# A change to a kernel

A Trainium2 kernel in raw Bass. Each change is traced through the code before it is run; then its result is given, and at the end why.

## The inputs

From the reference program:

~~~python
kernel_name = 'mk_gnn_preln_d1_gnn_r8_4a04e2'
_drawn_inputs = setup_inputs
def setup_inputs(seed: int=0):
    np.random.seed(seed)
    _w = jnp.asarray
    def _rec_inputs():
        import jax
        import jax.numpy as jnp
        _gk = jax.random.key(seed)
        x = -0.0003713 + 1 * jax.random.normal(jax.random.fold_in(_gk, 1), (12500, 128), jnp.float32)
        src = jax.random.randint(jax.random.fold_in(_gk, 2), (200000,), 0, 12500, jnp.int32)
        dst = jnp.minimum((12500 * jax.random.uniform(jax.random.fold_in(_gk, 3), (200000,)) ** 2.0).astype(jnp.int32), 99999)
        _o = jnp.argsort(dst, stable=True)
        src = src[_o]
        dst = dst[_o]
        edge_type_4 = jax.random.randint(jax.random.fold_in(_gk, 12), (200000,), 0, 4, jnp.int32)
        return (x, src, dst, edge_type_4)
    x, src, dst, edge_type_4 = _rec_inputs()
    def _L0_gnn_setup():
        import jax, jax.numpy as jnp
        import numpy as np
        N_NODES = 12500
        N_EDGES = 75000
        IN_FEATS = 128
        OUT_FEATS = 128
        N_ETYPES = 4
        key = jax.random.key(seed)
        k_x, k_ei, k_et, k_w, k_b = jax.random.split(key, 5)
        x = jax.random.normal(k_x, (N_NODES, IN_FEATS), dtype=jnp.float32)
        edge_index = jax.random.randint(k_ei, (2, N_EDGES), 0, N_NODES, dtype=jnp.int64)
        edge_types = jax.random.randint(k_et, (N_EDGES,), 0, N_ETYPES, dtype=jnp.int64)
        W = jax.random.normal(k_w, (N_ETYPES, IN_FEATS, OUT_FEATS), dtype=jnp.float32) * (1.0 / np.sqrt(IN_FEATS))
        b = jax.random.normal(k_b, (N_ETYPES, OUT_FEATS), dtype=jnp.float32) * 0.01
        return {'x': x, 'edge_index': edge_index, 'edge_types': edge_types, 'W': W, 'b': b}
    _L0_gnn_all = _L0_gnn_setup()
    _L0_gnn_in = {k: v for k, v in _L0_gnn_all.items() if k in ('W', 'b')}
    del _L0_gnn_all
    return {'x': x, 'src': src, 'dst': dst, 'edge_type_4': edge_type_4, 'L0_gnn_W': _L0_gnn_in['W'], 'L0_gnn_b': _L0_gnn_in['b']}
def setup_inputs(seed=0):
    import zlib
    import numpy as np
    out = dict(_drawn_inputs(seed))
    spreads = {}
    factors = {'L0_gnn_b': 2.754}
    for name, (base, spread) in spreads.items():
        noise = np.random.default_rng([zlib.crc32(name.encode()), seed]).standard_normal(out[name].shape)
        drawn = base * np.exp(spread * noise) if base else spread * noise
        out[name] = jnp.asarray(drawn.astype(out[name].dtype))
    for name, factor in factors.items():
        out[name] = (out[name] * factor).astype(out[name].dtype)
    return out
~~~

## The kernel

This version passes the check below.

~~~python
import concourse.bass as bass
import numpy as np
from concourse import mybir
F32 = mybir.dt.float32
I32 = mybir.dt.int32
ALU = mybir.AluOpType
ACT = mybir.ActivationFunctionType
AX = mybir.AxisListType
P = 128
EPS = 1e-5
SB_TILES = 8
SLOTS = 5
BANKS = 4
LAG = 3
EARLY_SBS = 15
EARLY_ROUNDS = 2
NARROW_ROUNDS = 2
GROUP = 14
STATS_STEPS = 7
LATE_ROUNDS = 2
STORE = 4
Y_SLOTS = 7
EARLY_LEAD = 8
DIRECT = 1
def gnn_program(nc, x, src, dst, etype, w, b, out, table):
    n_nodes, d = x.shape
    n_edges = src.shape[0]
    n_types = w.shape[0]
    ydim = n_types * d
    node_tiles = -(-n_nodes // P)
    full_node_tiles = n_nodes // P
    node_tail = n_nodes - full_node_tiles * P
    edge_tiles = -(-n_edges // P)
    full_edge_tiles = n_edges // P
    edge_tail = n_edges - full_edge_tiles * P
    groups = node_tiles // GROUP
    full_chunks = full_edge_tiles // P
    tail_rows = full_edge_tiles - full_chunks * P
    chunks = 2 * groups
    sb_per_chunk = P // SB_TILES
    full_sbs = edge_tiles // SB_TILES
    last_tiles = edge_tiles - full_sbs * SB_TILES
    rounds = (full_sbs - EARLY_SBS) // SLOTS
    early_tiles = EARLY_SBS * SB_TILES
    pad_dst = node_tiles * P - 1
    type_step = P
    late_sb = full_sbs - LATE_ROUNDS * SLOTS
    stores = -(-node_tiles // STORE)
    assert d == P and n_types * P == 512 and node_tiles % GROUP == 0 and GROUP % Y_SLOTS == 0 and GROUP % 2 == 0
    assert BANKS == LAG + 1 and SLOTS > LAG
    assert rounds * SLOTS + EARLY_SBS == full_sbs and last_tiles and edge_tail and node_tail
    assert full_node_tiles % GROUP == GROUP - 1 and full_chunks < chunks and early_tiles <= P and pad_dst >= n_nodes and node_tiles < type_step
    assert (stores - 1) * STORE < full_node_tiles
    def sb(name, shape, dt=F32):
        return nc.alloc_sbuf_tensor(name, shape, dt)
    def ps(name, shape):
        return nc.alloc_psum_tensor(name, shape, F32)
    def sem(name):
        return nc.alloc_semaphore(name)
    assert EARLY_SBS * EARLY_ROUNDS < rounds - LATE_ROUNDS and d == P
    acc = sb("acc", [P, node_tiles + 1, d])
    table_row = sb("table_row", [P, chunks, P], I32)
    dst_col = sb("dst_col", [P, chunks, P])
    ident = sb("ident", [P, P])
    node_iota = sb("node_iota", [P, P])
    scaled_iota = sb("scaled_iota", [P, P])
    own_tile = sb("own_tile", [P, P])
    next_tile = sb("next_tile", [P, P])
    cut = sb("cut", [1, 4], I32)
    src_direct = sb("src_direct", [P, DIRECT], I32)
    key_iota = sb("key_iota", [P, n_types, P])
    w_sb = sb("w_sb", [d, n_types, d])
    eps = sb("eps", [P, 1])
    lists = sb("lists", [P, 3 * chunks, P], I32)
    src_rows = lists[:, 0:chunks, :]
    type_rows = lists[:, chunks:2 * chunks, :]
    dst_rows = lists[:, 2 * chunks:3 * chunks, :]
    early_f = sb("early_f", [P, 2, P])
    lohi = sb("lohi", [P, 2, chunks])
    lohi_sb = sb("lohi_sb", [chunks, 2, sb_per_chunk], I32)
    ranges_by_chunk = sb("ranges_by_chunk", [chunks, sb_per_chunk, 4], I32)
    ranges = sb("ranges", [1, chunks, sb_per_chunk * 4], I32)
    sbs = chunks * sb_per_chunk
    assert SLOTS * SB_TILES <= 3 * chunks
    bias = sb("bias", [P, ydim])
    stats = sb("stats", [P, GROUP, 6])
    mean_var = sb("mean_var", [P, GROUP, 2])
    std = sb("std", [P, groups, GROUP])
    rstd = sb("rstd", [P, groups, GROUP])
    shift = sb("shift", [P, groups, GROUP])
    h = sb("h", [P, 2, d])
    h_t = sb("h_t", [P, 2, P])
    stage = sb("stage", [P, Y_SLOTS * ydim + 4 * P])
    y = stage[:, 0:Y_SLOTS * ydim].rearrange("p (k f) -> p k f", f=ydim)
    index_f = stage[:, Y_SLOTS * ydim:Y_SLOTS * ydim + 4 * P].rearrange("p (m n) -> p m n", n=P)
    src_col = sb("src_col", [P, early_tiles], I32)
    type_col = sb("type_col", [P, early_tiles])
    key_col = sb("key_col", [P, early_tiles])
    early_x = sb("early_x", [P, early_tiles, d])
    flat_early = early_x[:, :, :].rearrange("p t f -> p (t f)")
    freed = NARROW_ROUNDS * SB_TILES
    e_stats = sb("e_stats", [P, SB_TILES, 6])
    e_mean_var = sb("e_mean_var", [P, SB_TILES, 2])
    e_std = sb("e_std", [P, SB_TILES])
    e_rstd = sb("e_rstd", [P, SB_TILES])
    e_shift = sb("e_shift", [P, SB_TILES])
    y_flat = stage[:, 0:Y_SLOTS * ydim]
    e_h = stage[:, 0:SB_TILES * d].rearrange("p (t f) -> p t f", f=d)
    key_end = SB_TILES * d + 4 * ydim
    key_onehot = stage[:, SB_TILES * d:key_end].rearrange("p (u t f) -> p u t f", u=2, t=2)
    late_keys = flat_early[:, 0:freed * d].rearrange("p (u t f) -> p u t f", u=2, t=2)
    key_homes = [key_onehot[:, 0, :, :], key_onehot[:, 1, :, :], late_keys[:, 0, :, :], late_keys[:, 1, :, :]]
    assert len(key_homes) == SB_TILES // 2 and freed * d == 4 * ydim
    early_onehot = stage[:, key_end:key_end + SB_TILES * P].rearrange("p (t n) -> p t n", n=P)
    assert key_end + SB_TILES * P <= Y_SLOTS * ydim + 4 * P
    type_mask = sb("type_mask", [P, SB_TILES, P])
    h_sums = bias[:, :].rearrange("f (t n) -> f t n", n=P)
    edge_counts = sb("edge_counts", [P, P])
    b_rows = sb("b_rows", [P, d])
    own_messages = sb("messages", [P, SLOTS - 1, SB_TILES, d])
    own_onehot = sb("onehot", [P, SB_TILES, P])
    shared = [lists[:, k * SB_TILES:(k + 1) * SB_TILES, :].bitcast(F32) for k in range(SLOTS)]
    messages = [own_messages[:, k, :, :] for k in range(SLOTS - 1)] + [shared[SLOTS - 1]]
    onehots = [own_onehot[:, :, :]] + shared[0:SLOTS - 1]
    ps_y = ps("ps_y", [P, 2, 512])
    ps_sum = ps("ps_sum", [P, BANKS, 512])
    ps_t = ps_sum[:, BANKS - 2:BANKS, :]
    ps_i = ps("ps_i", [P, 4, P])
    ps_node = ps("ps_node", [P, P])
    ps_mark = ps_y[0:1, 1, ydim - 1:ydim]
    release = ident[:, :].bitcast(mybir.dt.bfloat16)
    ps_key = ps_i[:, :, :].rearrange("p t n -> p (t n)")
    loaded_src0 = sem("loaded_src0")
    loaded_first = sem("loaded_first")
    loaded_direct = sem("loaded_direct")
    loaded_edges = sem("loaded_edges")
    loaded_w = sem("loaded_w")
    loaded_b = sem("loaded_b")
    loaded_x = [sem(f"loaded_x{g}") for g in range(2)]
    loaded_x_rest = sem("loaded_x_rest")
    loaded_x_tail = sem("loaded_x_tail")
    consts = sem("consts")
    own_steps = sem("own_steps")
    pads_set = sem("pads_set")
    dve_consts = sem("dve_consts")
    iotas_in_psum = sem("iotas_in_psum")
    early_f_ready = sem("early_f_ready")
    early_transposed = sem("early_transposed")
    early_cols = sem("early_cols")
    index_f_ready = sem("index_f_ready")
    lohi_ready = sem("lohi_ready")
    index_transposed = sem("index_transposed")
    index_cols = sem("index_cols")
    lohi_transposed = sem("lohi_transposed")
    ranges_made = sem("ranges_made")
    ranges_ready = sem("ranges_ready")
    places_made = sem("places_made")
    key_places_made = sem("key_places_made")
    cut_steps = sem("cut_steps")
    cut_ready = sem("cut_ready")
    settled = sem("settled")
    masks = sem("masks")
    mask_cleared = sem("mask_cleared")
    last_window_added = sem("last_window_added")
    windows_summed = sem("windows_summed")
    stats_taken = sem("stats_taken")
    mean_var_ready = sem("mean_var_ready")
    std_ready = sem("std_ready")
    rstd_ready = sem("rstd_ready")
    norm_ready = sem("norm_ready")
    h_ready = sem("h_ready")
    h_transposed = sem("h_transposed")
    h_t_ready = sem("h_t_ready")
    y_done = sem("y_done")
    y_ready = sem("y_ready")
    y_stored = [sem(f"y_stored{k}") for k in range(Y_SLOTS)]
    slot_free = [sem(f"slot_free{k}") for k in range(SLOTS)]
    gathered = [sem(f"gathered{k}") for k in range(SLOTS)]
    early_gathered = sem("early_gathered")
    e_rows_ready = sem("e_rows_ready")
    stage_free = sem("stage_free")
    e_stats_taken = sem("e_stats_taken")
    e_mean_var_ready = sem("e_mean_var_ready")
    e_std_ready = sem("e_std_ready")
    e_rstd_ready = sem("e_rstd_ready")
    e_norm_ready = sem("e_norm_ready")
    e_h_ready = sem("e_h_ready")
    e_mask_ready = sem("e_mask_ready")
    e_used = sem("e_used")
    key_onehot_ready = sem("key_onehot_ready")
    key_onehot_free = sem("key_onehot_free")
    h_sums_ready = sem("h_sums_ready")
    onehot_ready = sem("onehot_ready")
    pair_done = sem("pair_done")
    pair_added = sem("pair_added")
    stored = sem("stored")
    flat_ranges = ranges[:, :, :].rearrange("p c s -> p (c s)")
    flat_rows = table_row[:, :, :].rearrange("p c t -> p (c t)")
    flat_dst = dst_col[:, :, :].rearrange("p c t -> p (c t)")
    flat_acc = acc[:, :, :].rearrange("p n f -> p (n f)")
    flat_shift = shift[:, :, :].rearrange("p g n -> p (g n)")
    flat_rstd = rstd[:, :, :].rearrange("p g n -> p (g n)")
    w_flat = w_sb[:, :, :].rearrange("i t o -> i (t o)")
    table_rows = table.rearrange("n (t f) -> (n t) f", f=d)
    chunk_edges = P * P
    max_pairs = full_sbs * node_tiles + node_tiles
    def wait(eng, signal, value):
        if not isinstance(value, int) or value > 0:
            eng.wait_ge(signal, value)
    def load_windows(eng, s):
        reg = eng.alloc_register(f"{eng.engine.name}_windows_{nc.next_id()}")
        eng.reg_load([reg], flat_ranges[0:1, bass.ds(s * 4 + 3, 1)])
        return eng.snap(reg, min_val=1, max_val=node_tiles), [reg]
    def counter(eng, name, start=0):
        reg = eng.alloc_register(f"{eng.engine.name}_{name}")
        eng.reg_mov(reg, start)
        return reg, lambda: eng.snap(reg, min_val=start, max_val=max_pairs + start)
    def groups_of(eng, group):
        group(0, False)
        with eng.Fori(1, groups - 1) as g:
            group(g, False)
        group(groups - 1, True)
    with nc.Block() as block:
        @block.sync
        def _(sp):
            lists = ((src_rows, src), (type_rows, etype), (dst_rows, dst))
            def load_chunks(rows, dram, a, z, signal):
                sp.dma_start(rows[:, a:z, :], dram[a * chunk_edges:z * chunk_edges].rearrange("(c r e) -> r c e", r=P, e=P)
                             ).then_inc(signal, 16)
            load_chunks(src_rows, src, 0, 1, loaded_src0)
            load_chunks(src_rows, src, 1, 2, loaded_first)
            for rows, dram in lists[1:]:
                load_chunks(rows, dram, 0, 2, loaded_first)
            sp.wait_ge(pads_set, 3)
            for rows, dram in lists:
                load_chunks(rows, dram, 2, full_chunks, loaded_edges)
                at = full_chunks * chunk_edges
                sp.dma_start(rows[0:tail_rows, full_chunks, :],
                             dram[at:at + tail_rows * P].rearrange("(r e) -> r e", e=P)).then_inc(loaded_edges, 16)
                at += tail_rows * P
                sp.dma_start(rows[tail_rows:tail_rows + 1, full_chunks, 0:edge_tail],
                             dram[at:at + edge_tail].rearrange("(r e) -> r e", r=1)).then_inc(loaded_edges, 16)
            def sp_group(g, tiles):
                if tiles:
                    wait(sp, loaded_x_rest, g * 16)
                    at = (g + 2) * GROUP
                    sp.dma_start(flat_acc[:, bass.ds(at * d, tiles * d)].rearrange("p (n f) -> p n f", f=d),
                                 x[bass.ds(at * P, tiles * P), :].rearrange("(n p) f -> p n f", p=P)).then_inc(loaded_x_rest, 16)
                for i in range(GROUP):
                    n = g * GROUP + i
                    sp.wait_ge(y_ready, n + 3)
                    sp.dma_start(table[bass.ds(n * P, P), :], y[:, i % Y_SLOTS, :]).then_inc(y_stored[i % Y_SLOTS], 16)
            sp_group(0, GROUP)
            with sp.Fori(1, groups - 3) as g:
                sp_group(g, GROUP)
            sp_group(groups - 3, full_node_tiles % GROUP)
            with sp.Fori(groups - 2, groups) as g:
                sp_group(g, 0)
            sp.wait_ge(ranges_made, 1)
            sp.dma_start(ranges[:, :, :], ranges_by_chunk[:, :, :].rearrange("c s k -> c (s k)")).then_inc(ranges_ready, 16)
            with sp.Fori(0, stores - 1) as c:
                sp.wait_ge(settled, c + 3)
                sp.dma_start(out[bass.ds(c * (STORE * P), STORE * P), :].rearrange("(n p) f -> p n f", p=P),
                             flat_acc[:, bass.ds(c * (STORE * d), STORE * d)].rearrange("p (n f) -> p n f", f=d)).then_inc(stored, 16)
            sp.wait_ge(stored, (stores + 1) * 16)
        @block.gpsimd
        def _(pool):
            pool.memset(ident[:, :], 0.0).then_inc(consts, 1)
            pool.wait_ge(consts, 1)
            pool.affine_select(out=ident[:, :], in_=ident[:, :], compare_op=ALU.not_equal, fill=1.0,
                               base=0, pattern=[[-1, P]], channel_multiplier=1).then_inc(consts, 1)
            pool.iota(node_iota[:, :], pattern=[[1, P]], base=0, channel_multiplier=0,
                      allow_small_or_imprecise_dtypes=True).then_inc(consts, 1)
            pool.iota(key_iota[:, :, :], pattern=[[type_step * P, n_types], [1, P]], base=0, channel_multiplier=0,
                      allow_small_or_imprecise_dtypes=True).then_inc(consts, 1)
            pool.memset(own_tile[:, :], 1.0).then_inc(consts, 1)
            pool.wait_ge(consts, 5)
            pool.affine_select(out=own_tile[:, :], in_=own_tile[:, :], compare_op=ALU.is_ge, fill=0.0,
                               base=0, pattern=[[-1, P]], channel_multiplier=1).then_inc(consts, 1)
            pool.wait_ge(loaded_direct, 16)
            for t in range(DIRECT):
                pool.indirect_dma_start(early_x[:, t, :], None, x,
                                        bass.IndirectOffsetOnAxis(ap=src_direct[:, t:t + 1], axis=0)).then_inc(early_gathered, 16)
            pool.wait_ge(early_cols, 1)
            for t in range(DIRECT, early_tiles):
                products = t * node_tiles // early_tiles - EARLY_LEAD
                if products > 0:
                    pool.wait_ge(y_done, products + 2)
                pool.indirect_dma_start(early_x[:, t, :], None, x,
                                        bass.IndirectOffsetOnAxis(ap=src_col[:, t:t + 1], axis=0)).then_inc(early_gathered, 16)
            for k in range(Y_SLOTS):
                pool.wait_ge(y_stored[k], 16 * node_tiles // Y_SLOTS)
            pool.wait_ge(index_cols, groups + 1)
            pool.wait_ge(lohi_ready, 2 * groups)
            def gather(i, k, tiles=SB_TILES):
                wait(pool, slot_free[k], i)
                at = (EARLY_SBS + i * SLOTS + k) * SB_TILES
                for t in range(tiles):
                    rows = edge_tail if at + t == full_edge_tiles else P
                    pool.indirect_dma_start(
                        messages[k][0:rows, t, :], None, table_rows,
                        bass.IndirectOffsetOnAxis(ap=flat_rows[0:rows, at + t:at + t + 1], axis=0)).then_inc(gathered[k], 16)
            for i in range(rounds):
                for k in range(SLOTS):
                    gather(i, k)
            gather(rounds, 0, last_tiles)
        @block.scalar
        def _(act):
            def load_x(a, z, signal):
                act.dma_start(acc[:, a:z, :], x[a * P:z * P, :].rearrange("(n p) f -> p n f", p=P)).then_inc(signal, 16)
            act.dma_start(src_direct[:, :], src[0:DIRECT * P].rearrange("(p t) -> p t", t=DIRECT)).then_inc(loaded_direct, 16)
            load_x(0, GROUP, loaded_x[0])
            act.dma_start(w_sb[:, :, :], w.rearrange("t i o -> i t o")).then_inc(loaded_w, 16)
            act.dma_start(bias[:, :], b.rearrange("(a t) o -> a (t o)", a=1).broadcast_to([P, ydim])).then_inc(loaded_w, 16)
            load_x(GROUP, 2 * GROUP, loaded_x[1])
            act.wait_ge(dve_consts, 3)
            act.dma_start(acc[0:node_tail, full_node_tiles, :], x[full_node_tiles * P:n_nodes, :]).then_inc(loaded_x_tail, 16)
            act.dma_start(b_rows[0:n_types, :], b).then_inc(loaded_b, 16)
            def make_std(g):
                act.wait_ge(mean_var_ready, (g + 1) * GROUP)
                nc.scalar.activation(std[:, g, :] if isinstance(g, int) else std[:, bass.ds(g, 1), :].rearrange("p a n -> p (a n)"),
                                     mean_var[:, :, 1], ACT.Sqrt,
                                     bias=eps[:, 0:1]).then_inc(std_ready, 1)
            def make_h(n, k):
                act.wait_ge(h_transposed, n)
                nc.scalar.activation(h[:, k, :], flat_acc[:, bass.ds(n * d, d)], ACT.Relu,
                                     bias=flat_shift[:, bass.ds(n, 1)],
                                     scale=flat_rstd[:, bass.ds(n, 1)]).then_inc(h_ready, 1)
            def index_columns(g):
                act.wait_ge(index_transposed, (g + 1) * 4)
                nc.scalar.copy(table_row[:, bass.ds(g * 2, 2), :], ps_i[:, 0:2, :])
                nc.scalar.copy(dst_col[:, bass.ds(g * 2, 2), :], ps_i[:, 2:4, :]).then_inc(index_cols, 1)
            make_std(0)
            act.wait_ge(norm_ready, 1)
            nc.scalar.activation(h[:, 0, :], acc[:, 0, :], ACT.Relu, bias=flat_shift[:, 0:1],
                                 scale=flat_rstd[:, 0:1]).then_inc(h_ready, 1)
            def act_group(g, last):
                for i in range(GROUP):
                    n = g * GROUP + i
                    if i < GROUP - 1:
                        make_h(n + 1, (i + 1) % 2)
                    elif not last:
                        act.wait_ge(norm_ready, g + 2)
                        make_h(n + 1, (i + 1) % 2)
                    act.wait_ge(h_transposed, n + 2)
                    act.wait_ge(y_done, n + 1)
                    nc.scalar.copy(h_t[:, i % 2, :], ps_t[:, i % 2, 0:P]).then_inc(h_t_ready, 1)
                    if i == STATS_STEPS + 2 and not last:
                        make_std(g + 1)
                index_columns(g)
            groups_of(act, act_group)
            act.wait_ge(stage_free, 1)
            act.wait_ge(ranges_ready, 16)
            pair_reg, pair = counter(act, "early_pair")
            with act.Fori(0, EARLY_SBS) as i:
                act.wait_ge(e_used, i + 1)
                nc.scalar.copy(e_h[:, :, :].rearrange("p t f -> p (t f)"),
                               flat_early[:, bass.ds(i * (SB_TILES * d), SB_TILES * d)]).then_inc(e_rows_ready, 1)
                act.wait_ge(e_mean_var_ready, (i + 1) * SB_TILES)
                nc.scalar.activation(e_std[:, :], e_mean_var[:, :, 1], ACT.Sqrt, bias=eps[:, 0:1]).then_inc(e_std_ready, 1)
                act.wait_ge(e_norm_ready, i + 1)
                for t in range(SB_TILES):
                    nc.scalar.activation(e_h[:, t, :], e_h[:, t, :], ACT.Relu,
                                         bias=e_shift[:, t:t + 1], scale=e_rstd[:, t:t + 1]).then_inc(e_h_ready, 1)
                windows, regs = load_windows(act, i)
                with act.Fori(0, windows):
                    p = pair()
                    act.wait_ge(key_onehot_free, p * (SB_TILES // 2) + (SB_TILES // 2 + 4))
                    nc.scalar.copy(h_sums[:, :, :], ps_y[:, 0, :].rearrange("f (t n) -> f t n", n=P))
                    nc.scalar.copy(edge_counts[:, :], ps_y[:, 1, 0:P]).then_inc(h_sums_ready, 1)
                    act.reg_add(pair_reg, pair_reg, 1)
                for r in regs:
                    act.free_register(r)
            act.wait_ge(cut_ready, 1)
            act.wait_ge(windows_summed, 1)
            cut_reg = act.alloc_register("act_settled")
            act.reg_load([cut_reg], cut[0:1, 1:2])
            with act.Fori(0, act.snap(cut_reg, min_val=1, max_val=stores)):
                act.sem_inc(settled, 1)
            act.wait_ge(cut_ready, 2)
            act.wait_ge(windows_summed, 2)
            act.reg_load([cut_reg], cut[0:1, 3:4])
            with act.Fori(0, act.snap(cut_reg, min_val=1, max_val=stores)):
                act.sem_inc(settled, 1)
            act.wait_ge(windows_summed, 3)
            act.sem_inc(settled, stores + 1)
            act.dma_start(out[(stores - 1) * STORE * P:full_node_tiles * P, :].rearrange("(n p) f -> p n f", p=P),
                          acc[:, (stores - 1) * STORE:full_node_tiles, :]).then_inc(stored, 16)
            act.dma_start(out[full_node_tiles * P:n_nodes, :], acc[0:node_tail, full_node_tiles, :]).then_inc(stored, 16)
        @block.vector
        def _(dve):
            nc.vector.memset(eps[:, :], EPS).then_inc(dve_consts, 1)
            nc.vector.memset(acc[:, full_node_tiles:node_tiles + 1, :], 0.0).then_inc(dve_consts, 1)
            nc.vector.memset(b_rows[:, :], 0.0).then_inc(dve_consts, 1)
            nc.vector.memset(type_mask[:, :, :], 0.0).then_inc(mask_cleared, 1)
            nc.vector.memset(dst_rows[:, full_chunks:chunks, :], pad_dst).then_inc(pads_set, 1)
            nc.vector.memset(src_rows[:, full_chunks:chunks, :], 0).then_inc(pads_set, 1)
            nc.vector.memset(type_rows[:, full_chunks:chunks, :], 0).then_inc(pads_set, 1)
            dve.wait_ge(loaded_src0, 16)
            nc.vector.tensor_copy(early_f[:, 0, :], src_rows[:, 0, :]).then_inc(early_f_ready, 1)
            dve.wait_ge(early_transposed, 1)
            nc.vector.tensor_copy(src_col[:, :], ps_i[:, 0, 0:early_tiles]).then_inc(early_cols, 1)
            dve.wait_ge(loaded_first, 3 * 16)
            nc.vector.tensor_copy(early_f[:, 1, :], type_rows[:, 0, :]).then_inc(early_f_ready, 1)
            dve.sem_inc(y_ready, 2)
            def take_stats(g, i):
                n = g * GROUP + i
                nc.vector.bn_stats(stats[:, i, :], flat_acc[:, bass.ds(n * d, d)]).then_inc(stats_taken, 1)
            def join_stats(i):
                nc.vector.bn_aggr(mean_var[:, i, :], stats[:, i, :]).then_inc(mean_var_ready, 1)
            def make_norm(g):
                dve.wait_ge(std_ready, g + 1)
                nc.vector.reciprocal(rstd[:, bass.ds(g, 1), :], std[:, bass.ds(g, 1), :]).then_inc(rstd_ready, 1)
                dve.wait_ge(rstd_ready, g + 1)
                nc.vector.scalar_tensor_tensor(out=shift[:, bass.ds(g, 1), :], in0=mean_var[:, :, 0].unsqueeze(1),
                                               scalar=-1.0, in1=rstd[:, bass.ds(g, 1), :],
                                               op0=ALU.mult, op1=ALU.mult).then_inc(norm_ready, 1)
            index_steps = (STATS_STEPS + 1, STATS_STEPS + 2, STATS_STEPS + 4, STATS_STEPS + 5)
            def index_to_f32(g, part):
                two = bass.ds(g * 2, 2)
                if part == 0:
                    if not isinstance(g, int):
                        dve.wait_ge(loaded_edges, 9 * 16)
                    wait(dve, index_transposed, g * 4)
                    nc.vector.scalar_tensor_tensor(out=index_f[:, 0:2, :], in0=src_rows[:, two, :], scalar=float(n_types),
                                                   in1=type_rows[:, two, :], op0=ALU.mult, op1=ALU.add).then_inc(index_f_ready, 1)
                elif part == 1:
                    nc.vector.tensor_scalar(index_f[:, 2:4, :], dst_rows[:, two, :], 1.0 / P, None, ALU.mult).then_inc(index_f_ready, 1)
                else:
                    nc.vector.tensor_reduce(lohi[:, part - 2, two], dst_rows[:, two, :], AX.X,
                                            (ALU.min, ALU.max)[part - 2]).then_inc(lohi_ready, 1)
            dve.wait_ge(loaded_x[0], 16)
            for i in range(GROUP):
                take_stats(0, i)
            dve.wait_ge(stats_taken, GROUP)
            for i in range(GROUP):
                join_stats(i)
            make_norm(0)
            dve.wait_ge(loaded_w, 32)
            def dve_group(g, last):
                first = isinstance(g, int) and g == 0
                if first:
                    dve.wait_ge(loaded_x[1], 16)
                    dve.wait_ge(loaded_x_tail, 16)
                elif not last:
                    dve.wait_ge(loaded_x_rest, g * 16)
                for i in range(GROUP):
                    n = g * GROUP + i
                    if i == STATS_STEPS + 3 and not last:
                        make_norm(g + 1)
                    joined = []
                    if not last and i <= STATS_STEPS:
                        for m in range(i * GROUP // STATS_STEPS, min((i + 1) * GROUP // STATS_STEPS, GROUP)):
                            take_stats(g + 1, m)
                        joined = range(max(i - 1, 0) * GROUP // STATS_STEPS, i * GROUP // STATS_STEPS)
                    if joined:
                        dve.wait_ge(stats_taken, (g + 1) * GROUP + joined[-1] + 1)
                    wait(dve, y_stored[i % Y_SLOTS], (g * (GROUP // Y_SLOTS) + i // Y_SLOTS) * 16)
                    dve.wait_ge(y_done, n + 3)
                    nc.vector.tensor_tensor(y[:, i % Y_SLOTS, :], ps_y[:, i % 2, :], bias[:, :], ALU.add).then_inc(y_ready, 1)
                    for m in joined:
                        join_stats(m)
                    if i in index_steps:
                        index_to_f32(g, index_steps.index(i))
            groups_of(dve, dve_group)
            dve.wait_ge(lohi_transposed, 2)
            for m, op in enumerate((ALU.min, ALU.max)):
                nc.vector.tensor_reduce(lohi_sb[:, m, :], ps_t[0:chunks, m, 0:P].rearrange("c (s t) -> c s t", t=SB_TILES),
                                        AX.X, op).then_inc(own_steps, 1)
            nc.vector.memset(ranges_by_chunk[:, :, :], 0).then_inc(own_steps, 1)
            dve.wait_ge(own_steps, 3)
            nc.vector.tensor_scalar(ranges_by_chunk[:, :, 2], lohi_sb[:, 0, :], P.bit_length() - 1, None,
                                    ALU.arith_shift_right).then_inc(own_steps, 1)
            nc.vector.tensor_tensor(ranges_by_chunk[:, :, 0], lohi_sb[:, 1, :], lohi_sb[:, 0, :], ALU.subtract).then_inc(own_steps, 1)
            dve.wait_ge(own_steps, 5)
            nc.vector.scalar_tensor_tensor(out=ranges_by_chunk[:, :, 1], in0=ranges_by_chunk[:, :, 2], scalar=-float(P),
                                           in1=lohi_sb[:, 0, :], op0=ALU.mult, op1=ALU.add).then_inc(own_steps, 1)
            nc.vector.tensor_scalar(ranges_by_chunk[:, :, 0], ranges_by_chunk[:, :, 0], P.bit_length() - 1, None,
                                    ALU.arith_shift_right).then_inc(own_steps, 1)
            dve.wait_ge(own_steps, 7)
            nc.vector.tensor_scalar_add(ranges_by_chunk[:, :, 3], ranges_by_chunk[:, :, 0], 1.0).then_inc(own_steps, 1)
            dve.wait_ge(own_steps, 8)
            nc.vector.tensor_scalar(ranges_by_chunk[:, :, 0], ranges_by_chunk[:, :, 2], float(d), None, ALU.mult).then_inc(ranges_made, 1)
            nc.vector.memset(ps_sum[:, :, 0:d], 0.0).then_inc(pair_added, 1)
            dve.wait_ge(early_transposed, 2)
            nc.vector.tensor_copy(type_col[:, :], ps_i[:, 0, 0:early_tiles]).then_inc(own_steps, 1)
            dve.wait_ge(own_steps, 9)
            dve.wait_ge(index_cols, groups + 1)
            dve.wait_ge(consts, 6)
            nc.vector.scalar_tensor_tensor(out=key_col[:, :], in0=type_col[:, :], scalar=float(type_step),
                                           in1=dst_col[:, 0, 0:early_tiles], op0=ALU.mult, op1=ALU.add).then_inc(own_steps, 1)
            nc.vector.tensor_scalar(scaled_iota[:, :], node_iota[:, :], 1.0 / P, None, ALU.mult).then_inc(masks, 1)
            nc.vector.tensor_scalar(key_iota[:, :, :], key_iota[:, :, :], 1.0 / P, None, ALU.mult).then_inc(masks, 1)
            nc.vector.tensor_scalar(next_tile[:, :], own_tile[:, :], -1.0, 1.0, ALU.mult, ALU.add).then_inc(masks, 1)
            dve.wait_ge(own_steps, 10)
            dve.wait_ge(ranges_ready, 16)
            for k in range(Y_SLOTS):
                dve.wait_ge(y_stored[k], 16 * node_tiles // Y_SLOTS)
            low_tiles = flat_ranges.rearrange("p (s k) -> p s k", k=4)[:, :, 2]
            nc.vector.tensor_reduce(cut[:, 0:1], low_tiles[:, late_sb - LAG:], AX.X, ALU.min).then_inc(cut_steps, 1)
            nc.vector.tensor_reduce(cut[:, 2:3], low_tiles[:, full_sbs - LAG + 1:], AX.X, ALU.min).then_inc(cut_steps, 1)
            dve.wait_ge(cut_steps, 2)
            for n in (0, 2):
                nc.vector.tensor_scalar(cut[:, n:n + 1], cut[:, n:n + 1], STORE.bit_length() - 1, None, ALU.arith_shift_right).then_inc(cut_steps, 1)
            dve.wait_ge(cut_steps, 4)
            nc.vector.tensor_scalar_add(cut[:, 1:2], cut[:, 0:1], 1.0).then_inc(cut_ready, 1)
            nc.vector.tensor_tensor(cut[:, 3:4], cut[:, 2:3], cut[:, 0:1], ALU.subtract).then_inc(cut_steps, 1)
            dve.wait_ge(cut_steps, 5)
            nc.vector.tensor_scalar_add(cut[:, 3:4], cut[:, 3:4], 1.0).then_inc(cut_ready, 1)
            dve.wait_ge(early_gathered, 16 * early_tiles)
            dve.sem_inc(stage_free, 1)
            dve.sem_inc(key_onehot_free, 4)
            dve.wait_ge(h_ready, node_tiles)
            dve.wait_ge(mask_cleared, 1)
            dve.wait_ge(masks, 3)
            pair_reg, pair = counter(dve, "pair", 1)
            p_reg, early_count = counter(dve, "early_pair")
            needed_reg = dve.alloc_register("dve_pairs_needed")
            at_reg, _ = counter(dve, "at")
            place_reg, _ = counter(dve, "place")
            tile_reg, _ = counter(dve, "tile")
            at_regs = [counter(dve, f"at_{n}_pairs_back")[0] for n in range(1, LAG + 1)]
            place_regs = [counter(dve, f"place_{n}_pairs_back")[0] for n in range(1, LAG + 1)]
            def add_sums(place_reg, at_reg, bank, signal):
                place = dve.snap(place_reg, min_val=0, max_val=P - 1)
                at = dve.snap(at_reg, min_val=0, max_val=(node_tiles - 1) * P)
                sums = ps_sum[:, bank, 0:d]
                for n, mine in enumerate((own_tile, next_tile)):
                    rows = flat_acc[:, bass.ds(at + n * d, d)]
                    ins = nc.vector.scalar_tensor_tensor(out=rows, in0=sums, scalar=mine[:, bass.ds(place, 1)], in1=rows,
                                                         op0=ALU.mult, op1=ALU.add)
                ins.then_inc(signal, 1)
            def pairs_needed():
                return dve.snap(needed_reg, min_val=1, max_val=max_pairs + LAG)
            def make_onehot(s, home, tiles, tile, needed):
                dve.wait_ge(pair_done, needed)
                nc.vector.scalar_tensor_tensor(
                    out=home[:, 0:tiles, :],
                    in0=ps_node[:, :].unsqueeze(1).broadcast_to([P, tiles, P]),
                    scalar=node_iota[:, bass.ds(tile, 1)],
                    in1=flat_dst[:, bass.ds(s * SB_TILES, tiles)].unsqueeze(2).broadcast_to([P, tiles, P]),
                    op0=ALU.add, op1=ALU.is_equal).then_inc(onehot_ready, 1)
            def next_pair(q):
                dve.wait_ge(pair_done, q)
                add_sums(place_regs[LAG - 1], at_regs[LAG - 1], bass.ds((q + 1) % BANKS, 1), pair_added)
                for n in range(LAG - 1, 0, -1):
                    dve.reg_mov(at_regs[n], at_regs[n - 1])
                    dve.reg_mov(place_regs[n], place_regs[n - 1])
                dve.reg_mov(at_regs[0], at_reg)
                dve.reg_mov(place_regs[0], place_reg)
                dve.reg_add(needed_reg, pair_reg, LAG)
                dve.reg_add(pair_reg, pair_reg, 1)
            def superblock(s, home, tiles, keys=0):
                windows_reg = dve.alloc_register(f"dve_windows_{nc.next_id()}")
                dve.reg_load([at_reg, place_reg, tile_reg, windows_reg], flat_ranges[0:1, bass.ds(s * 4, 4)])
                windows = dve.snap(windows_reg, min_val=1, max_val=node_tiles)
                place = dve.snap(place_reg, min_val=0, max_val=P - 1)
                dve.reg_add(needed_reg, pair_reg, 1)
                dve.reg_alu(needed_reg, needed_reg, 1, ALU.logical_shift_right)
                with dve.Fori(0, windows):
                    q, needed = pair(), pairs_needed()
                    tile = dve.snap(tile_reg, min_val=0, max_val=node_tiles - 1)
                    dve.wait_ge(pair_added, q)
                    nc.vector.scalar_tensor_tensor(out=ps_node[:, :], in0=node_iota[:, :], scalar=node_iota[:, bass.ds(place, 1)],
                                                   in1=scaled_iota[:, :], op0=ALU.is_lt, op1=ALU.add).then_inc(places_made, 1)
                    if keys:
                        nc.vector.scalar_tensor_tensor(out=ps_i[:, :, :], in0=node_iota[:, :].unsqueeze(1).broadcast_to([P, n_types, P]),
                                                       scalar=node_iota[:, bass.ds(place, 1)], in1=key_iota[:, :, :],
                                                       op0=ALU.is_lt, op1=ALU.add).then_inc(key_places_made, 1)
                    dve.wait_ge(places_made, q)
                    make_onehot(s, home, tiles, tile, needed)
                    if keys:
                        p = early_count()
                        dve.wait_ge(key_places_made, p + 1)
                        for u in range(tiles // 2):
                            dve.wait_ge(key_onehot_free, p * (tiles // 2) + (u + 5 - keys))
                            nc.vector.scalar_tensor_tensor(
                                out=key_homes[u % keys],
                                in0=ps_key.unsqueeze(1).broadcast_to([P, 2, ydim]),
                                scalar=node_iota[:, bass.ds(tile, 1)],
                                in1=key_col[:, bass.ds(s * SB_TILES + 2 * u, 2)].unsqueeze(2).broadcast_to([P, 2, ydim]),
                                op0=ALU.add, op1=ALU.is_equal).then_inc(key_onehot_ready, 1)
                        dve.reg_add(p_reg, p_reg, 1)
                    next_pair(q)
                    dve.reg_add(tile_reg, tile_reg, 1)
                    dve.reg_add(at_reg, at_reg, d)
                dve.free_register(windows_reg)
            def settled_windows():
                dve.wait_ge(pair_added, pair())
                dve.sem_inc(windows_summed, 1)
            def finish_windows():
                last = pair()
                for n in range(LAG):
                    dve.wait_ge(pair_done, last + n)
                    dve.wait_ge(pair_added, last)
                    wait(dve, last_window_added, n)
                    add_sums(place_regs[LAG - 1 - n], at_regs[LAG - 1 - n], bass.ds((last + (1 + n)) % BANKS, 1), last_window_added)
                dve.wait_ge(last_window_added, LAG)
                dve.sem_inc(windows_summed, 1)
            def early_rows(i):
                dve.wait_ge(e_rows_ready, i + 1)
                for t in range(SB_TILES):
                    nc.vector.bn_stats(e_stats[:, t, :], e_h[:, t, :]).then_inc(e_stats_taken, 1)
                dve.wait_ge(e_stats_taken, (i + 1) * SB_TILES)
                dve.wait_ge(e_used, i + 1)
                nc.vector.tensor_tensor(
                    type_mask[:, :, 0:n_types], node_iota[:, 0:n_types].unsqueeze(1).broadcast_to([P, SB_TILES, n_types]),
                    type_col[:, bass.ds(i * SB_TILES, SB_TILES)].unsqueeze(2).broadcast_to([P, SB_TILES, n_types]),
                    ALU.is_equal).then_inc(e_mask_ready, 1)
                for t in range(SB_TILES):
                    nc.vector.bn_aggr(e_mean_var[:, t, :], e_stats[:, t, :]).then_inc(e_mean_var_ready, 1)
            def early_norm(i):
                dve.wait_ge(e_std_ready, i + 1)
                nc.vector.reciprocal(e_rstd[:, :], e_std[:, :]).then_inc(e_rstd_ready, 1)
                dve.wait_ge(e_rstd_ready, i + 1)
                nc.vector.scalar_tensor_tensor(out=e_shift[:, :], in0=e_mean_var[:, :, 0], scalar=-1.0,
                                               in1=e_rstd[:, :], op0=ALU.mult, op1=ALU.mult).then_inc(e_norm_ready, 1)
            def early_round(i, keys):
                s = EARLY_SBS + i * (EARLY_ROUNDS * SLOTS)
                for m in range(EARLY_ROUNDS * SLOTS):
                    superblock(s + m, onehots[m % SLOTS], SB_TILES)
                    if m == LAG:
                        early_rows(i)
                    elif m == 2 * LAG:
                        early_norm(i)
                superblock(i, early_onehot, SB_TILES, keys)
            with dve.Fori(0, NARROW_ROUNDS) as i:
                early_round(i, 2)
            with dve.Fori(NARROW_ROUNDS, EARLY_SBS) as i:
                early_round(i, SB_TILES // 2)
            def table_rounds(a, z):
                with dve.Fori(a, z) as i:
                    for k in range(SLOTS):
                        superblock(EARLY_SBS + i * SLOTS + k, onehots[k], SB_TILES)
            table_rounds(EARLY_SBS * EARLY_ROUNDS, rounds - LATE_ROUNDS)
            settled_windows()
            table_rounds(rounds - LATE_ROUNDS, rounds)
            superblock(full_sbs, onehots[0], last_tiles)
            settled_windows()
            finish_windows()
        @block.tensor
        def _(pe):
            pe.wait_ge(consts, 2)
            pe.wait_ge(early_f_ready, 1)
            nc.tensor.transpose(ps_i[:, 0, :], early_f[:, 0, :], ident[:, :]).then_inc(early_transposed, 1)
            def transpose_h(n, k):
                pe.wait_ge(h_ready, n + 1)
                nc.tensor.transpose(ps_t[:, k, 0:P], h[:, k, :], ident[:, :]).then_inc(h_transposed, 1)
            def pe_group(g, last):
                for i in range(GROUP):
                    n = g * GROUP + i
                    if not (last and i == GROUP - 1):
                        transpose_h(n + 1, (i + 1) % 2)
                    pe.wait_ge(h_t_ready, n + 1)
                    pe.wait_ge(y_ready, n + 1)
                    nc.tensor.matmul(ps_y[:, i % 2, :], h_t[:, i % 2, :], w_flat, start=True, stop=True).then_inc(y_done, 1)
                    if i == GROUP - 2:
                        pe.wait_ge(index_f_ready, (g + 1) * 2)
                        pe.wait_ge(index_cols, g + 1)
                        for m in range(4):
                            nc.tensor.transpose(ps_i[:, m, :], index_f[:, m, :], ident[:, :]).then_inc(index_transposed, 1)
            pe.sem_inc(h_transposed, 1)
            pe.sem_inc(y_done, 2)
            pe.wait_ge(early_cols, 1)
            pe.sem_inc(index_cols, 1)
            pe.wait_ge(loaded_w, 32)
            transpose_h(0, 0)
            groups_of(pe, pe_group)
            pe.wait_ge(h_t_ready, node_tiles)
            pe.wait_ge(lohi_ready, 2 * groups)
            for m in range(2):
                nc.tensor.transpose(ps_t[0:chunks, m, 0:P], lohi[:, m, :], ident[:, :]).then_inc(lohi_transposed, 1)
            pe.wait_ge(early_f_ready, 2)
            pe.wait_ge(index_cols, groups + 1)
            nc.tensor.transpose(ps_i[:, 0, :], early_f[:, 1, :], ident[:, :]).then_inc(early_transposed, 1)
            pe.wait_ge(loaded_b, 16)
            pe.wait_ge(ranges_ready, 16)
            pe.wait_ge(y_ready, node_tiles + 2)
            pe.sem_inc(pair_done, LAG)
            pe.sem_inc(e_used, 1)
            pair_reg, pair = counter(pe, "pair", 1)
            p_reg, early_count = counter(pe, "early_pair")
            def superblock(s, k, tiles, needed, release_slot=True):
                windows, regs = load_windows(pe, s)
                with pe.Fori(0, windows):
                    q = pair()
                    pe.wait_ge(gathered[k], needed)
                    pe.wait_ge(pair_added, q)
                    pe.wait_ge(onehot_ready, q)
                    for t in range(tiles):
                        ins = nc.tensor.matmul(ps_sum[:, bass.ds(q % BANKS, 1), 0:d], onehots[k][:, t, :], messages[k][:, t, :],
                                               start=(t == 0), stop=(t == tiles - 1))
                    ins.then_inc(pair_done, 1)
                    pe.reg_add(pair_reg, pair_reg, 1)
                if release_slot:
                    nc.tensor.matmul(ps_mark, release[:, 0:1], release[:, 0:1], start=True, stop=True).then_inc(slot_free[k], 1)
                for r in regs:
                    pe.free_register(r)
            def early_superblock(i, keys):
                windows, regs = load_windows(pe, i)
                with pe.Fori(0, windows):
                    q, p = pair(), early_count()
                    pe.wait_ge(e_mask_ready, i + 1)
                    pe.wait_ge(onehot_ready, q)
                    for t in range(SB_TILES):
                        nc.tensor.matmul(ps_y[:, 1, 0:P], type_mask[:, t, :], early_onehot[:, t, :],
                                         start=(t == 0), stop=(t == SB_TILES - 1))
                    pe.wait_ge(e_h_ready, (i + 1) * SB_TILES)
                    for u in range(SB_TILES // 2):
                        pe.wait_ge(key_onehot_ready, p * (SB_TILES // 2) + (u + 1))
                        for t in range(2):
                            ins = nc.tensor.matmul(ps_y[:, 0, :], e_h[:, 2 * u + t, :], key_homes[u % keys][:, t, :],
                                                   start=(u == 0 and t == 0), stop=(u == SB_TILES // 2 - 1 and t == 1))
                        ins.then_inc(key_onehot_free, 1)
                    pe.wait_ge(pair_added, q)
                    pe.wait_ge(h_sums_ready, p + 1)
                    for t in range(n_types):
                        nc.tensor.matmul(ps_sum[:, bass.ds(q % BANKS, 1), 0:d], h_sums[:, t, :], w_sb[:, t, :],
                                         start=(t == 0), stop=False)
                    nc.tensor.matmul(ps_sum[:, bass.ds(q % BANKS, 1), 0:d], edge_counts[:, :], b_rows[:, :],
                                     start=False, stop=True).then_inc(pair_done, 1)
                    pe.reg_add(pair_reg, pair_reg, 1)
                    pe.reg_add(p_reg, p_reg, 1)
                pe.sem_inc(e_used, 1)
                for r in regs:
                    pe.free_register(r)
            def table_round(i):
                for k in range(SLOTS):
                    superblock(EARLY_SBS + i * SLOTS + k, k, SB_TILES, (i + 1) * (16 * SB_TILES))
            for a, z, keys in ((0, NARROW_ROUNDS, 2), (NARROW_ROUNDS, EARLY_SBS, SB_TILES // 2)):
                with pe.Fori(a, z) as i:
                    for m in range(EARLY_ROUNDS):
                        table_round(i * EARLY_ROUNDS + m)
                    early_superblock(i, keys)
            with pe.Fori(EARLY_SBS * EARLY_ROUNDS, rounds) as i:
                table_round(i)
            superblock(full_sbs, 0, last_tiles, rounds * 16 * SB_TILES + 16 * last_tiles, False)
_INS = ["x", "src", "dst", "edge_type_4", "L0_gnn_W", "L0_gnn_b"]
def kernel(**inputs):
    import concourse.bacc as _bacc
    from concourse.bass_utils import run_bass_kernel_spmd as _run
    nc = _bacc.Bacc("TRN2", target_bir_lowering=False, num_devices=1)
    arrays, args = {}, []
    for name in _INS:
        a = np.ascontiguousarray(inputs[name])
        arrays[f"in_{name}"] = a
        args.append(nc.dram_tensor(f"in_{name}", a.shape, mybir.dt.from_np(a.dtype), kind="ExternalInput").ap())
    n_nodes, d = inputs["x"].shape
    n_types = inputs["L0_gnn_W"].shape[0]
    args.append(nc.dram_tensor("out", (n_nodes, d), F32, kind="ExternalOutput").ap())
    rows = -(-n_nodes // P) * P
    args.append(nc.dram_tensor("message_table", (rows, n_types * d), F32).ap())
    gnn_program(nc, *args)
    r = _run(nc, [arrays], core_ids=[0])
    return r.results[0]["out"]
~~~

## The check

Each version is built for the chip and then run in the instruction-level simulator with its race detector on. The run must end, and the outputs must be finite and agree with the reference within bounds. A version can fail by a data race, a semaphore race, a deadlock, NaN or inf, wrong values, a read of memory that it has not written, or a refusal by the build. The simulator fills memory that was never written with NaN and refuses most reads of bytes that still belong to an earlier tile.

## Change 1, to the kernel above

~~~diff
--- before.py
+++ after.py
@@ -21,6 +21,7 @@
 STORE = 4
 Y_SLOTS = 7
 EARLY_LEAD = 8
+IN_FLIGHT = 2
 DIRECT = 1
 def gnn_program(nc, x, src, dst, etype, w, b, out, table):
     n_nodes, d = x.shape
@@ -297,6 +298,10 @@
                 at = (EARLY_SBS + i * SLOTS + k) * SB_TILES
                 for t in range(tiles):
                     rows = edge_tail if at + t == full_edge_tiles else P
+                    before = i * (SLOTS * SB_TILES) + k * SB_TILES + t - IN_FLIGHT
+                    if before >= 0:
+                        before_round, before_slot = before // (SLOTS * SB_TILES), before // SB_TILES % SLOTS
+                        pool.wait_ge(gathered[before_slot], (before_round * SB_TILES + before % SB_TILES + 1) * 16)
                     pool.indirect_dma_start(
                         messages[k][0:rows, t, :], None, table_rows,
                         bass.IndirectOffsetOnAxis(ap=flat_rows[0:rows, at + t:at + t + 1], axis=0)).then_inc(gathered[k], 16)
~~~

### Trace

1. The diff, hunk by hunk.
   - Hunk 1 adds the constant `IN_FLIGHT = 2`.
   - Hunk 2, in `gather`, computes `before` and adds `pool.wait_ge(gathered[before_slot], ...)` ahead of each indirect DMA once two have been issued. It touches the `gathered[0..4]` semaphores on the Pool queue. No buffer, bank, shape or index operand changes.

2. Sizes. 200000 edges give `edge_tiles` = 1563, `full_edge_tiles` = 1562 and `edge_tail` = 64. `full_sbs` = 195, `last_tiles` = 3 and `rounds` = (195-15)/5 = 36. One round issues 40 gathers, 8 per slot. `gather` is called from Python `range` loops, so `i`, `k` and `t` are ints, and the `//`, `%` and `if before >= 0` are build-time arithmetic. The build has nothing new to refuse here: `wait_ge` with an int is used throughout.

3. Is the index arithmetic right?
   - i=0, k=0, t=0 and t=1 give before = -2 and -1, so no wait.
   - t=2 gives before 0: slot 0, value 16.
   - k=1, t=0 gives before 6: slot 0, value 112. t=1 gives before 7: slot 0, value 128.
   - Middle, i=10, k=3, t=4: before = 400+24+2 = 426, round 10, slot 426//8%5 = 53%5 = 3, tile 2, value (80+3)*16 = 1328.
   - i=1, k=0, t=0: before 38, slot 4, tile 6, value 112.
   - Last, i=36, k=0, t=2: before = 1440, round 36, slot 0, value (288+1)*16 = 4624.

   Each value is the nominal cumulative count after the gather two places back. The arithmetic closes.

4. Can the new wait hang? Each target counts only gathers already issued earlier on the same Pool stream. A gather's completion needs no later Pool instruction. `slot_free[k]` is waited before, as it was, and PE frees slot k in round i-1 once `pe.wait_ge(gathered[k], needed)` with needed = i*128 is met, which the gathers already issued satisfy. The pair of gathers at the end of the previous slot is issued before that wait, so PE is not starved. No cycle forms.

5. Do the increments behind each new wait belong to one settled set? Take i=0, k=0, t=2. Issued so far are gather 0 with `.then_inc(gathered[0], 16)` and gather 1 with `.then_inc(gathered[0], 16)`. Nothing stood between them, since t=1 has before = -1. The wait is `gathered[0] >= 16`. The Trainium skill's page on DMA bandwidth and descriptors says that a DMA's 16 arrives as separate +1 writes from engines that finish independently, and that two DMAs in flight on one semaphore let a wait for the first pass on increments of the second. Ten from gather 0 and six from gather 1 meet 16 with gather 0 unfinished. Different increments can meet this wait.

6. Does a later wait restore the order? At t=3 the wait is 32 with gathers 1 and 2 outstanding and gather 0 itself possibly unfinished; up to 48 may be posted, and 32 can be any mix. At t=7 the wait is 96 with 112 possible. At k=1, t=0 the wait is 112 with 128 possible from slot 0. Only k=1, t=1, at 128, demands every increment posted to slot 0 and so is unambiguous. Seven of every eight waits are therefore ambiguous in a full round.

7. Does being on one Pool queue order the two gathers? The same page states that two DMAs on the same engine or queue are not ordered in completion, and nothing orders DMAs across the 16 engines. Gather 1 waits on nothing of gather 0. The order is not supplied.

8. How did the earlier code use the semaphore? PE waits `(i + 1) * (16 * SB_TILES)`: 128 in round 0, all eight gathers, and round 1's gathers on that slot come only after `slot_free[k]`. Such a wait needs every posted increment. Likewise `loaded_x_rest` is waited to `g * 16` before its next DMA, `early_gathered` only at its total 16*120, and `y_stored` is split per slot. The new waits are the first on a partial count with two DMAs outstanding.

9. Is data harmed? The new waits guard no read or write: `messages[k]` is still guarded for PE by the complete count and for Pool by `slot_free[k]`. PE's target for the last superblock, 36*128+48 = 4656, is unchanged. Values stay right, and no data race follows.

10. Weighing. Deadlock, wrong values and build refusal are closed by steps 2, 4 and 9. What remains is the wait at value 16 on `gathered[0]` with two gathers in flight, present on every schedule by construction and met at the third table gather. The run is forecast to end with a semaphore race there; the one doubt is whether the detector takes same-queue gathers as ordered.

Verdict before the run: it fails with a semaphore race (chance of passing: 12 in 100).

### Result

The version failed with a semaphore race.

~~~text
SemaphoreRace: Pool (I-972) waits for semaphore $156 gathered0 >= 16, which can be met by Pool (I-966) (incremented it to 16) and also by Pool (I-969) (incremented it to 32): on hardware the wait may pass after either.
~~~

## Trying a fix

Step 5 found it: Pool (I-972), the wait `gathered0 >= 16`, can pass on increments of I-966 or I-969, both in flight. A repair needs one semaphore per in-flight position, alternating by tile; that keeps two gathers outstanding, while PE waits for both semaphores' full counts.

~~~diff
--- before.py
+++ after.py
@@ -177,5 +177,5 @@
     y_stored = [sem(f"y_stored{k}") for k in range(Y_SLOTS)]
     slot_free = [sem(f"slot_free{k}") for k in range(SLOTS)]
-    gathered = [sem(f"gathered{k}") for k in range(SLOTS)]
+    gathered = [[sem(f"gathered{k}_{n}") for n in range(IN_FLIGHT)] for k in range(SLOTS)]
     early_gathered = sem("early_gathered")
     e_rows_ready = sem("e_rows_ready")
@@ -302,8 +302,9 @@
                     if before >= 0:
                         before_round, before_slot = before // (SLOTS * SB_TILES), before // SB_TILES % SLOTS
-                        pool.wait_ge(gathered[before_slot], (before_round * SB_TILES + before % SB_TILES + 1) * 16)
+                        pool.wait_ge(gathered[before_slot][before % IN_FLIGHT],
+                                     (before_round * (SB_TILES // IN_FLIGHT) + before % SB_TILES // IN_FLIGHT + 1) * 16)
                     pool.indirect_dma_start(
                         messages[k][0:rows, t, :], None, table_rows,
-                        bass.IndirectOffsetOnAxis(ap=flat_rows[0:rows, at + t:at + t + 1], axis=0)).then_inc(gathered[k], 16)
+                        bass.IndirectOffsetOnAxis(ap=flat_rows[0:rows, at + t:at + t + 1], axis=0)).then_inc(gathered[k][t % IN_FLIGHT], 16)
             for i in range(rounds):
                 for k in range(SLOTS):
@@ -690,5 +691,6 @@
                 with pe.Fori(0, windows):
                     q = pair()
-                    pe.wait_ge(gathered[k], needed)
+                    for n in range(IN_FLIGHT):
+                        pe.wait_ge(gathered[k][n], needed[n])
                     pe.wait_ge(pair_added, q)
                     pe.wait_ge(onehot_ready, q)
@@ -732,5 +734,5 @@
             def table_round(i):
                 for k in range(SLOTS):
-                    superblock(EARLY_SBS + i * SLOTS + k, k, SB_TILES, (i + 1) * (16 * SB_TILES))
+                    superblock(EARLY_SBS + i * SLOTS + k, k, SB_TILES, [(i + 1) * (16 * (SB_TILES // IN_FLIGHT))] * IN_FLIGHT)
             for a, z, keys in ((0, NARROW_ROUNDS, 2), (NARROW_ROUNDS, EARLY_SBS, SB_TILES // 2)):
                 with pe.Fori(a, z) as i:
@@ -740,5 +742,6 @@
             with pe.Fori(EARLY_SBS * EARLY_ROUNDS, rounds) as i:
                 table_round(i)
-            superblock(full_sbs, 0, last_tiles, rounds * 16 * SB_TILES + 16 * last_tiles, False)
+            superblock(full_sbs, 0, last_tiles,
+                       [rounds * 16 * (SB_TILES // IN_FLIGHT) + 16 * len(range(n, last_tiles, IN_FLIGHT)) for n in range(IN_FLIGHT)], False)
 _INS = ["x", "src", "dst", "edge_type_4", "L0_gnn_W", "L0_gnn_b"]
 def kernel(**inputs):
~~~

Each semaphore now has one gather outstanding: the next gather on it follows the wait for the previous one, or follows `slot_free[k]` after PE's wait. Full rounds give 64 on each; the last superblock needs 36*64+32 = 2336 and 36*64+16 = 2320. The new risks are the five added semaphores, which likely fit, and a miscount, which would hang. The arithmetic closes, so a pass is likely. Chance of passing: 92 in 100.

The patched version passed the check.

The pass confirms that Pool's waits and PE's paired waits are unambiguous and that the counts close; the patched version was not run on a chip. The patch cures the fault and keeps the limit of two gathers in flight, at the price of five more semaphores. The forecast says of a miscount that it "would hang": that holds for a count set too high, while one set too low could let a wait pass early.

## Why change 1 failed

The deciding rule is in the Trainium skill's DMA page: the 16 arrives as +1 writes from engines that finish independently, so two DMAs in flight can fill a partial count together. Before the change, PE's full count `(i + 1) * (16 * SB_TILES)` and `slot_free[k]` protected these lines.

Only the checker objects. On a chip an early pass would merely let more than two gathers be in flight, as the original kernel allowed. The messages stay guarded by PE's wait for the full count and by `slot_free[k]`. That rests on the code; not run.

The trace in hindsight. Step 5 decided it. Step 7 removed the defence that one Pool queue orders completions, and step 8 explained why the older full-count waits were sound. Recounted, steps 3, 6 and 9 hold in their numbers: 426 gives slot 3 and 1328, seven of eight waits are ambiguous, and the last target is 4656, which the patched version splits into 2336 and 2320. The result settles step 10's doubt for this wait: the detector does not take the increments of these two same-queue gathers on `gathered[0]` as ordered. Step 9's finding, that no data is harmed, follows from the code; the first run stopped at the semaphore race and does not test it.

To carry over. When a change adds a wait on a semaphore that several DMAs raise, check at each wait whether some increment that it does not count is ordered neither after the wait nor after the increments that it counts. If there is one, the count identifies no particular DMA, even on one queue.
